# Attention core regrouped by head quad: score steps of one matmul per PSUM bank, both query-set pairs summed in one output bank, seven-deep probability ring

A Trainium2 kernel in raw Bass, reviewed for correctness before it was run.

## The reference

~~~python
import numpy as np
import jax
import jax.numpy as jnp
def _softmax(x, axis=-1):
    return jax.nn.softmax(x, axis=axis)
def _gelu(x):
    return jax.nn.gelu(x, approximate=True)
def _silu(x):
    return jax.nn.silu(x)
def _sigmoid(x):
    return jax.nn.sigmoid(x)
def _layernorm(x, axis=-1, eps=1e-05):
    m = jnp.mean(x, axis=axis, keepdims=True)
    v = jnp.var(x, axis=axis, keepdims=True)
    return (x - m) / jnp.sqrt(v + eps)
def _scatter_add(tgt, idx, src, axis=0):
    return tgt.at[idx].add(src)
def _segment_sum(src, seg, n):
    return jax.ops.segment_sum(src, seg, n)
kernel_name = 'mk_hybrid_d1_jaxref_r8_02353d'
def setup_inputs(seed: int=0):
    np.random.seed(seed)
    _w = jnp.asarray
    def _L0_attn_a_setup():
        import jax, jax.numpy as jnp
        import numpy as np
        B, L, D_MODEL, D_STATE = (8, 512, 128, 64)
        key = jax.random.key(seed)
        k1, k2, k3, k4 = jax.random.split(key, 4)
        u = jax.random.normal(k1, (B, L, D_MODEL), dtype=jnp.float32)
        A_log = jnp.log(jnp.arange(1, D_STATE + 1, dtype=jnp.float32))
        D = jax.random.normal(k2, (D_MODEL,), dtype=jnp.float32)
        C_re = jax.random.normal(k3, (D_MODEL, D_STATE), dtype=jnp.float32)
        C_im = jax.random.normal(k4, (D_MODEL, D_STATE), dtype=jnp.float32)
        log_dt = jnp.log(jnp.full((D_MODEL,), 0.01, dtype=jnp.float32))
        return {'u': u, 'A_log': A_log, 'D': D, 'C_re': C_re, 'C_im': C_im, 'log_dt': log_dt}
    _L0_attn_a_in = _L0_attn_a_setup()
    def _L0_attn_b_setup():
        import math
        import jax, jax.numpy as jnp
        import numpy as np
        N_EMBD = 128
        N_HEAD = 16
        N_QUERY_SETS = 4
        B, T = (8, 128)
        key = jax.random.key(seed)
        kx, kw1, kw2 = jax.random.split(key, 3)
        C = N_EMBD
        x = jax.random.normal(kx, (B, T, C), dtype=jnp.float32)
        W_attn = jax.random.normal(kw1, ((N_QUERY_SETS + 2) * C, C), dtype=jnp.float32) * (1.0 / math.sqrt(C))
        W_proj = jax.random.normal(kw2, (C, N_QUERY_SETS * C), dtype=jnp.float32) * (1.0 / math.sqrt(N_QUERY_SETS * C))
        return {'x': x, 'W_attn': W_attn, 'W_proj': W_proj}
    _L0_attn_b_in = _L0_attn_b_setup()
    def _L0_ffn_setup():
        import jax, jax.numpy as jnp
        import numpy as np
        D_MODEL = 128
        NUM_EXPERTS = 8
        TOP_K = 2
        B, S = (4, 256)
        key = jax.random.key(seed)
        ks = jax.random.split(key, 7)
        scale_in = 1.0 / np.sqrt(D_MODEL)
        scale_hid = 1.0 / np.sqrt(2 * D_MODEL)
        return {'x': jax.random.normal(ks[0], (B, S, D_MODEL), dtype=jnp.float32), 'Wg': jax.random.normal(ks[1], (D_MODEL, NUM_EXPERTS), dtype=jnp.float32) * scale_in, 'bg': jnp.zeros((NUM_EXPERTS,), dtype=jnp.float32), 'W1': jax.random.normal(ks[2], (NUM_EXPERTS, D_MODEL, 2 * D_MODEL), dtype=jnp.float32) * scale_in, 'b1': jnp.zeros((NUM_EXPERTS, 2 * D_MODEL), dtype=jnp.float32), 'W2': jax.random.normal(ks[3], (NUM_EXPERTS, 2 * D_MODEL, D_MODEL), dtype=jnp.float32) * scale_hid, 'b2': jnp.zeros((NUM_EXPERTS, D_MODEL), dtype=jnp.float32)}
    _L0_ffn_in = _L0_ffn_setup()
    _d = {'L0_attn_a_u': _L0_attn_a_in['u'], 'L0_attn_a_A_log': _L0_attn_a_in['A_log'], 'L0_attn_a_D': _L0_attn_a_in['D'], 'L0_attn_a_C_re': _L0_attn_a_in['C_re'], 'L0_attn_a_C_im': _L0_attn_a_in['C_im'], 'L0_attn_a_log_dt': _L0_attn_a_in['log_dt'], 'L0_attn_b_W_attn': _L0_attn_b_in['W_attn'], 'L0_attn_b_W_proj': _L0_attn_b_in['W_proj'], 'L0_ffn_Wg': _L0_ffn_in['Wg'], 'L0_ffn_bg': _L0_ffn_in['bg'], 'L0_ffn_W1': _L0_ffn_in['W1'], 'L0_ffn_b1': _L0_ffn_in['b1'], 'L0_ffn_W2': _L0_ffn_in['W2'], 'L0_ffn_b2': _L0_ffn_in['b2']}
    _x0 = _d['L0_attn_a_u']
    _d['L0_attn_a_u'] = jax.random.normal(jax.random.fold_in(jax.random.key(seed), 1), (16, 256, 128), dtype=_x0.dtype)
    del _x0
    return _d
def reference(L0_attn_a_u, L0_attn_a_A_log, L0_attn_a_D, L0_attn_a_C_re, L0_attn_a_C_im, L0_attn_a_log_dt, L0_attn_b_W_attn, L0_attn_b_W_proj, L0_ffn_Wg, L0_ffn_bg, L0_ffn_W1, L0_ffn_b1, L0_ffn_W2, L0_ffn_b2):
    def _L0_attn_a_ref(u, A_log, D, C_re, C_im, log_dt):
        import jax, jax.numpy as jnp
        import numpy as np
        B, L, D_MODEL, D_STATE = (8, 512, 128, 64)
        L_ = u.shape[1]
        dt = jnp.exp(log_dt)
        A = -jnp.exp(A_log)
        t = jnp.arange(L_, dtype=u.dtype)
        at = dt[:, None, None] * A[None, None, :] * t[None, :, None]
        K = jnp.einsum('mn,mln->ml', C_re, jnp.exp(at))
        u_f = jnp.fft.rfft(u.transpose(0, 2, 1), n=2 * L_)
        k_f = jnp.fft.rfft(K, n=2 * L_)
        y = jnp.fft.irfft(u_f * k_f, n=2 * L_)[..., :L_]
        return y.transpose(0, 2, 1) + u * D
    def _L0_attn_b_ref(x, W_attn, W_proj):
        import math
        import jax, jax.numpy as jnp
        import numpy as np
        N_EMBD = 128
        N_HEAD = 16
        N_QUERY_SETS = 4
        B, T = (8, 128)
        Bz, Tz, C = x.shape
        hd = C // N_HEAD
        scale = 1.0 / math.sqrt(hd)
        qkv = x @ W_attn.T
        parts = jnp.split(qkv, N_QUERY_SETS + 2, axis=-1)
        k = parts[-2].reshape(Bz, Tz, N_HEAD, hd).transpose(0, 2, 1, 3)
        v = parts[-1].reshape(Bz, Tz, N_HEAD, hd).transpose(0, 2, 1, 3)
        causal = jnp.tril(jnp.ones((Tz, Tz), dtype=bool))
        outs = []
        for g in range(N_QUERY_SETS):
            q = parts[g].reshape(Bz, Tz, N_HEAD, hd).transpose(0, 2, 1, 3)
            att = jnp.einsum('bhqd,bhkd->bhqk', q, k) * scale
            att = jnp.where(causal, att, -jnp.inf)
            att = jax.nn.softmax(att, axis=-1)
            y = jnp.einsum('bhqk,bhkd->bhqd', att, v)
            outs.append(y.transpose(0, 2, 1, 3).reshape(Bz, Tz, C))
        combined = jnp.concatenate(outs, axis=-1)
        return combined @ W_proj.T
    def _L0_ffn_ref(x, Wg, bg, W1, b1, W2, b2):
        import jax, jax.numpy as jnp
        import numpy as np
        D_MODEL = 128
        NUM_EXPERTS = 8
        TOP_K = 2
        B, S = (4, 256)
        Bb, Ss, D = x.shape
        E = Wg.shape[1]
        xf = x.reshape(-1, D)
        logits = xf @ Wg + bg
        probs = jax.nn.softmax(logits, axis=-1)
        w, idx = jax.lax.top_k(probs, TOP_K)
        w = w / jnp.sum(w, axis=-1, keepdims=True)
        comb = jnp.sum(jax.nn.one_hot(idx, E, dtype=xf.dtype) * w[..., None], axis=1)
        h = jax.nn.relu(jnp.einsum('nd,edh->enh', xf, W1) + b1[:, None, :])
        y = jnp.einsum('enh,ehd->end', h, W2) + b2[:, None, :]
        out = jnp.einsum('end,ne->nd', y, comb)
        return out.reshape(Bb, Ss, D)
    x = L0_attn_a_u
    x = x + _L0_attn_a_ref(_layernorm(x, axis=-1), L0_attn_a_A_log, L0_attn_a_D, L0_attn_a_C_re, L0_attn_a_C_im, L0_attn_a_log_dt)
    x = x + _L0_ffn_ref(_layernorm(x, axis=-1), L0_ffn_Wg, L0_ffn_bg, L0_ffn_W1, L0_ffn_b1, L0_ffn_W2, L0_ffn_b2)
    x = x + _L0_attn_b_ref(_layernorm(x, axis=-1), L0_attn_b_W_attn, L0_attn_b_W_proj)
    x = x + _L0_ffn_ref(_layernorm(x, axis=-1), L0_ffn_Wg, L0_ffn_bg, L0_ffn_W1, L0_ffn_b1, L0_ffn_W2, L0_ffn_b2)
    return x
_drawn_inputs = setup_inputs
def setup_inputs(seed=0):
    import zlib
    import numpy as np
    out = dict(_drawn_inputs(seed))
    spreads = {'L0_attn_a_log_dt': (-4.605170249938965, 0.2),
     'L0_ffn_bg': (0.0, 0.8),
     'L0_ffn_b1': (0.0, 0.8),
     'L0_ffn_b2': (0.0, 0.8)}
    factors = {}
    for name, (base, spread) in spreads.items():
        noise = np.random.default_rng([zlib.crc32(name.encode()), seed]).standard_normal(out[name].shape)
        drawn = base * np.exp(spread * noise) if base else spread * noise
        out[name] = jnp.asarray(drawn.astype(out[name].dtype))
    for name, factor in factors.items():
        out[name] = (out[name] * factor).astype(out[name].dtype)
    return out
~~~

## The kernel before

This version passed the check below.

Parts that the change does not touch are left out, as marked.

~~~python
import math
from contextlib import ExitStack
from dataclasses import dataclass
import numpy as np
import concourse.bass as bass
from concourse import mybir
F32 = mybir.dt.float32
F16 = mybir.dt.float16
U32 = mybir.dt.uint32
I32 = mybir.dt.int32
ALU = mybir.AluOpType
ACT = mybir.ActivationFunctionType
AX_X = mybir.AxisListType.X
P = 128
BATCH, SEQ, D = 16, 256, 128
HALVES = SEQ // P
TILES = BATCH * HALVES
STATES = 64
EXPERTS, HIDDEN = 8, 256
HBLK = HIDDEN // P
HEADS, SETS = 16, 4
HD = D // HEADS
EPS = 1e-5
FREQ = 2 * SEQ
BANK = 512
CONV_BATCHES = 4
CONV_CHUNKS = BATCH // CONV_BATCHES
CONV_TILES = CONV_BATCHES * HALVES
FFN_TILES = 4
FFN_CHUNKS = TILES // FFN_TILES
CH = FFN_TILES * P
QUADS, LANES = 4, 4
SLOT = 32
SCALE = 1.0 / math.sqrt(HD)
PAIRS = SETS // 2
TILE = 3 * BANK
GROUPS = QUADS * PAIRS
STEPS_B = 2 * GROUPS
TURNS = GROUPS // 2
PROBS = 6
WEIGH_LAG = 4
KEYS, SWAPPED = SETS, SETS + 1
RDEN_MIN, RDEN_MAX = 1e-15, 1e25
MASKED = -1e38
WSCALE = 64.0
W_MIN, W_MAX, B1_MAX = 2.0 ** -3, 2.0 ** 7, 2.0 ** 13
PRODUCTS = ((0, 0), (0, 1), (1, 0))
HRING = 4
LAG = 2
ERING = 8
ROWS = 2 * LANES * HD
def dft_constants():
    n = np.arange(SEQ)
    f = np.arange(SEQ)
    ang = 2.0 * np.pi * np.outer(f, n) / FREQ
# ... lines 56 to 64 left out
    weight[0] = 1.0 / FREQ
    inverse = np.concatenate([weight * cos, np.concatenate([nyq[None] / FREQ, (weight * sin)[1:]])])
    def by_sample(m):
        return np.ascontiguousarray(m.T.reshape(HALVES, P, m.shape[0]).transpose(1, 0, 2)).astype(np.float32)
    inv = np.ascontiguousarray(inverse.reshape(4, P, SEQ).transpose(1, 0, 2)).astype(np.float32)
    return by_sample(forward), by_sample(taps), inv
def shape_constants():
    forward, taps, inverse = dft_constants()
    k = np.arange(P)[:, None]
    return {
        "c_forward": forward,
        "c_taps": taps,
        "c_inverse": inverse,
        "c_ramp": np.tile(np.arange(SEQ, dtype=np.float32), (P, 1)),
        "c_eye": np.eye(P, dtype=np.float32),
        "c_masked": np.stack([np.where(np.arange(SEQ)[None, :] <= k + P * h, 0.0, MASKED) for h in range(HALVES)],
                             axis=1).astype(np.float32),
        "c_expert": np.tile(np.arange(EXPERTS, dtype=np.float32), (P, FFN_TILES, 1)),
# ... lines 83 to 86 left out
def build_in(nc, dr, out, ctx):
    def sb(name, shape, dt=F32, of=ctx):
        return of.enter_context(nc.sbuf_tensor(name, shape, dt))
    def sem(name):
        return ctx.enter_context(nc.semaphore(name))
    psum = ctx.enter_context(nc.psum_tensor("psum", [P, 8 * BANK], F32))
# ... lines 93 to 129 left out
    with ExitStack() as own:
# ... lines 131 to 135 left out
        w1_whole = sb("w1_whole", [P, EXPERTS, HIDDEN], of=own)
        w2_whole = sb("w2_whole", [P, EXPERTS * HBLK, D], of=own)
        neg_a, dt, z = sb("neg_a", [P, STATES], of=own), sb("dt", [P, 1], of=own), sb("z", [P, STATES], of=own)
        decay = sb("decay", [P, ERING, SEQ], of=own)
        chain = sb("chain", [P, 2, SEQ], of=own)
        spread = sb("spread", [P, ERING, P], of=own)
        ktap = sb("ktap", [P, HALVES, D], of=own)
        khat = sb("khat", [P, 5, D], of=own)
        prod = sb("prod", [P, 2, 4, BANK], of=own)
        yhat = sb("yhat", [P, 2, 4, BANK], of=own)
    with ExitStack() as own:
        at_x = sb("at_x", [P, 2, 2, SEQ], F16, of=own)
        parts = sb("parts", [P, 2, 2, SETS + 2, SEQ], F16, of=own)
        qstack = sb("qstack", [P, 2, QUADS, SETS, SEQ], F16, of=own)
        kstack = sb("kstack", [P, 2, QUADS, SEQ], F16, of=own)
        vstack = sb("vstack", [P, 2, HALVES, HEADS, SLOT], of=own)
        with ExitStack() as inner:
            sb("prob_first_steps", [P, 2, TILE], of=inner)
            hidden_first = sb("hidden_first", [P, HRING, HBLK, CH], of=inner)
            hidden_parts_first = sb("hidden_parts_first", [P, HRING, 2, HBLK, CH], F16, of=inner)
        prob = sb("prob", [P, PROBS, TILE], of=own)
        o_tok = sb("o_tok", [P, 2, BANK], of=own)
        o_norm = sb("o_norm", [P, PAIRS, 2 * 2 * LANES, SLOT], of=own)
        rden = sb("rden", [P, TURNS, 2 * 2 * LANES, 2], of=own)
        o_rows = sb("o_rows", [P, PAIRS, HALVES, 2, P], of=own)
    with ExitStack() as own:
        hidden_second = sb("hidden_second", [P, HRING, HBLK, CH], of=own)
        hidden_parts_second = sb("hidden_parts_second", [P, HRING, 2, HBLK, CH], F16, of=own)
    with ExitStack() as own:
        hidden_whole = sb("hidden_whole", [P, HRING, HBLK, CH], of=own)
        gen_w1 = sb("gen_w1", [P, EXPERTS, HIDDEN], of=own)
        gen_w2 = sb("gen_w2", [P, EXPERTS * HBLK, D], of=own)
    with ExitStack() as own:
        gen_xt = sb("gen_xt", [P, SEQ], of=own)
        gen_qk = sb("gen_qk", [P, SETS + 1, SEQ], of=own)
        gen_v = sb("gen_v", [P, HALVES, D], of=own)
        q_h, k_h = sb("gen_q_head", [HD, SETS, SEQ], of=own), sb("gen_k_head", [HD, SEQ], of=own)
        v_h = sb("gen_v_head", [P, HALVES, HD], of=own)
        gen_masked = sb("gen_masked", [P, HALVES, SEQ], of=own)
        raw = sb("gen_scores", [P, SETS, HALVES, SEQ], of=own)
# ... lines 176 to 178 left out
        turned_w = sb("gen_turned", [P, SETS, 4 * P], of=own)
        o_h = sb("gen_out", [P, SETS * HALVES, HD], of=own)
        gen_tok, gen_rows = sb("gen_out_tokens", [P, SETS * D], of=own), sb("gen_out_rows", [P, SETS * P], of=own)
    BH = BATCH * HEADS
    kept_x = nc.dram_tensor("kept_x", [P, TILES, D], F32, kind="Internal").ap()
    scratch = nc.dram_tensor("qk_parts", [2, ROWS, QUADS, SETS + 2, SEQ], F16, kind="Internal").ap()
    dq = nc.dram_tensor("gen_q", [BH, SETS, HD, SEQ], F32, kind="Internal").ap()
    dk = nc.dram_tensor("gen_k", [BH, HD, SEQ], F32, kind="Internal").ap()
    dv = nc.dram_tensor("gen_v_rows", [BH, SEQ, HD], F32, kind="Internal").ap()
    do = nc.dram_tensor("gen_o", [BH, SETS, SEQ, HD], F32, kind="Internal").ap()
# ... lines 189 to 191 left out
    w2_rows = dr["L0_ffn_W2"].rearrange("e (k p) d -> p (e k) d", p=P)
    s_small, s_forward, s_dft, s_w1, s_w2, s_expw, s_attw = (sem(n) for n in (
        "landed_small", "landed_forward", "landed_dft", "landed_w1", "landed_w2", "landed_expert_rows",
        "landed_attn_weights"))
    s_x = [sem(f"landed_x{i}") for i in range(CONV_CHUNKS)]
    s_kept, s_stored = sem("kept_x_stored"), sem("out_stored")
    SMALL, DFT, EXPW, ATTW = 6 * 16, 2 * 16, 5 * 16, 2 * 16
    @dataclass
# ... lines 200 to 205 left out
    def new_norm(tag):
        return Norm(*(sem(f"{tag}_{n}") for n in ("bn_stats", "bn_aggr", "var_eps", "rstd", "normed")))
    conv_norm, expert_norm, mixed_norm = new_norm("conv"), new_norm("expert"), new_norm("mixed")
    half_ready = sem("minus_half_set")
    dt_ready, z_ready, decayed, spread_up, chained, tapped, skip_added = (sem(n) for n in (
        "neg_a_dt", "z_ready", "decayed", "spread_ready", "chained", "tapped", "skip_added"))
    ktap_copied, khat_up, khat_copied = sem("ktap_copied"), sem("khat_up"), sem("khat_copied")
    scaled, high_cut, low_cut = (sem(n) for n in ("weights_scaled", "high_cut", "low_cut"))
    transformed, multiplied, combined, inverted, conv_out = (sem(n) for n in (
        "transformed", "multiplied", "combined", "inverted", "conv_out"))
    xt_up, xt_copied, xt_high, xt_low, logit_up, routed, gap_exp = (sem(n) for n in (
        "xt_up", "xt_copied", "xt_high", "xt_low", "logits_up", "routed", "gap_exp"))
    combt_up, combt_copied, base_up, based = (sem(n) for n in ("comb_t_up", "comb_t_copied", "base_up", "based"))
    hid_up, relued, low_first, low_second, down_up, accum = (sem(n) for n in (
        "hidden_up", "relued", "low_first_half", "low_second_half", "down_up", "accumulated"))
    STEPS = 12
    STACK = 2 * 2 * LANES * 16
    ranged, range_up, counted, count_up, judged = (sem(n) for n in (
        "weight_ranged", "weight_range_up", "counted", "count_up", "judged"))
    zeroed, at_up, at_high, at_low, qkv_up, hi_done, lo_done, v_up, v_copied = (sem(n) for n in (
        "v_zeroed", "at_x_up", "at_x_high", "at_x_low", "qkv_up", "qk_high", "qk_low", "v_up", "v_copied"))
    s_parts = [sem(f"parts_stored{i}") for i in range(2)]
    s_stack = [sem(f"stack_landed{i}") for i in range(2)]
    third_free, scored, exped, masked, weighed = (sem(n) for n in (
        "third_bank_free", "scored", "exped", "masked", "weighed"))
    turned, inverted_den, o_normed, rows_up, in_count, projected, attn_done = (sem(n) for n in (
        "out_turned", "den_inverted", "out_normed", "rows_turned", "range_counted", "projected", "attn_done"))
    g_stream, g_weights = sem("gen_stream_landed"), sem("gen_weights_landed")
    g_pe, g_act, g_dve, g_dma = (sem(n) for n in ("gen_tensor", "gen_scalar", "gen_vector", "gen_dma"))
    l_in, l_p, l_v, l_t, l_a, l_out = (sem(n) for n in (
        "loop_loads", "loop_tensor", "loop_vector", "loop_inverse", "loop_scalar", "loop_stores"))
    IN, PEN, VN, AN, OUTN = 16 * (2 + HALVES), 3, 5, 2, 16 * SETS
    @dataclass
    class Experts:
        at: int
        whole: bool
        x: object
        y: object
        hidden: object
        hidden_parts: object
# ... lines 246 to 248 left out
    second = Experts(FFN_CHUNKS, False, stream, mixed, hidden_second, hidden_parts_second, w1, w2)
    gen_first = Experts(2 * FFN_CHUNKS, True, stream, mixed, hidden_whole, None, gen_w1, gen_w2)
    gen_second = Experts(3 * FFN_CHUNKS, True, stream, mixed, hidden_whole, None, gen_w1, gen_w2)
    def vector_norm_stats(e, norm, i, x, t0, n):
        for t in range(t0, t0 + n):
# ... lines 254 to 259 left out
    def gpsimd_norm_rstd(e, norm, i, t0, n):
        e.wait_ge(norm.agg, i + 1)
        e.tensor_scalar(vareps[:, t0:t0 + n], meanvar[:, t0:t0 + n, 1], EPS, None, ALU.add).then_inc(norm.eps, 1)
        e.wait_ge(norm.eps, i + 1)
        e.tensor_tensor(rstd[:, t0:t0 + n], vareps[:, t0:t0 + n], minus_half[:, t0:t0 + n], ALU.pow)\
         .then_inc(norm.rstd, 1)
    def vector_norm_out(e, norm, i, x, t0, n):
        e.wait_ge(norm.rstd, i + 1)
        for t in range(t0, t0 + n):
            last = e.tensor_scalar(normed[:, t, :], x[:, t, :], meanvar[:, t, 0:1], rstd[:, t:t + 1],
                                   ALU.subtract, ALU.mult)
        last.then_inc(norm.out, 1)
    def vector_conv_stats(e, ch):
# ... lines 273 to 311 left out
    FORWARD_AT = (26, 34, 42, 50)
# ... lines 313 to 330 left out
    def vector_taps(e):
        e.wait_ge(dt_ready, 1)
        e.tensor_scalar(z[:], neg_a[:], dt[:, 0:1], -1.0, ALU.mult, ALU.mult).then_inc(z_ready, 1)
        e.wait_ge(s_small, SMALL)
        for n in range(STATES):
# ... lines 336 to 342 left out
            if n % 2:
# ... lines 344 to 348 left out
                else:
                    e.wait_ge(chained, j - 1)
                    e.scalar_tensor_tensor(out=chain[:, j % 2, :], in0=decay[:, r, :], scalar=c_re[:, n:n + 1],
                                           in1=chain[:, j % 2, :], op0=ALU.mult, op1=ALU.add).then_inc(chained, 1)
            else:
                if n >= ERING:
                    e.wait_ge(tapped, (n - ERING) // 2 + 1)
                e.tensor_scalar(spread[:, r, :], eye[:], c_re[:, n:n + 1], None, ALU.mult).then_inc(spread_up, 1)
        e.wait_ge(chained, STATES // 2)
        e.tensor_tensor(chain[:, 0, 0:1], chain[:, 0, 0:1], skip_d[:], ALU.add).then_inc(skip_added, 1)
# ... lines 359 to 384 left out
    CUTS = [(flat, [cut[:, k].rearrange("p e h -> p (e h)") for k in range(2)])
            for flat, cut in ((w1_flat, w1), (w2_flat, w2), (qkv_flat, wqkv_parts))]
    def scalar_cut_weights(e):
        for i, (whole, landed) in enumerate(((w1_flat, s_w1), (w2_flat, s_w2))):
            e.wait_ge(landed, 16)
            e.mul(whole, whole, WSCALE).then_inc(scaled, 1)
            e.wait_ge(scaled, i + 1)
            e.copy(CUTS[i][1][0], whole).then_inc(high_cut, 1)
        e.wait_ge(s_attw, ATTW)
        e.mul(qkv_flat, wqkv[:], WSCALE).then_inc(scaled, 1)
        e.wait_ge(scaled, 3)
        e.copy(CUTS[2][1][0], qkv_flat).then_inc(high_cut, 1)
# ... lines 397 to 403 left out
    FORWARD_ORDER = (0, 2, 1, 3)
# ... lines 405 to 446 left out
    def vector_residual(e, ch):
        for h in range(HALVES):
            e.wait_ge(inverted, HALVES * ch + h + 1)
            half = stream[:, ch * CONV_TILES:(ch + 1) * CONV_TILES, :].rearrange("p (b h) m -> p h b m", h=HALVES)[:, h]
            e.tensor_tensor(half, bank(4 + h).rearrange("p (b m) -> p b m", m=D), half, ALU.add).then_inc(conv_out, 1)
    def bias_bank(m, ch):
        return bank(6) if m is second and ch == 0 else bank(7)
# ... lines 454 to 483 left out
    def tensor_logits(e, m, ch):
# ... lines 485 to 488 left out
        if n:
            e.wait_ge(based, n)
        for i in range(FFN_TILES):
            last = e.matmul(bias_bank(m, ch)[:, i * EXPERTS:(i + 1) * EXPERTS], xt[:, s, i * P:(i + 1) * P], wg[:], start=True,
# ... lines 493 to 513 left out
    def vector_combine(e, m, ch):
# ... lines 515 to 518 left out
        e.wait_ge(gap_exp, n + 1)
        e.tensor_scalar(wpair[:, s, 1, :], gap[:, s, :], 1.0, None, ALU.add).then_inc(routed, 1)
        e.wait_ge(routed, at + 6)
        e.reciprocal(wpair[:, s, 0, :], wpair[:, s, 1, :]).then_inc(routed, 1)
        e.wait_ge(routed, at + 7)
        e.tensor_tensor(wpair[:, s, 1, :], wpair[:, s, 0, :], gap[:, s, :], ALU.mult).then_inc(routed, 1)
        for k in range(2):
            last = e.tensor_tensor(pick[:, s, k], expert_no[:],
# ... lines 527 to 538 left out
        e.wait_ge(routed, at + 11)
        e.tensor_scalar(comb_y[:, s], comb[:, s], 1.0 if m.whole else 1.0 / WSCALE, None, ALU.mult).then_inc(routed, 1)
    def tensor_comb_t(e, m, ch):
        n, s = m.at + ch, ch % 2
# ... lines 543 to 563 left out
    def vector_base(e, m, ch):
# ... lines 565 to 567 left out
        e.tensor_tensor(m.y[:, t0:t0 + FFN_TILES, :], bias_bank(m, ch).rearrange("p (t m) -> p t m", m=D),
                        m.x[:, t0:t0 + FFN_TILES, :], ALU.add).then_inc(based, 1)
    def tensor_up(e, m, ch, ex):
        s, i = ch % 2, (m.at + ch) * EXPERTS + ex
# ... lines 572 to 574 left out
        for k in range(HBLK):
# ... lines 576 to 579 left out
            if m.whole:
                e.matmul(bank(u % 4), m.w1[:, ex, cols], xt[:, s, :], start=True, stop=True).then_inc(hid_up, 1)
            else:
                for n, (w_part, x_part) in enumerate(PRODUCTS):
# ... lines 584 to 630 left out
    def vector_accumulate(e, m, ch, ex):
        s, i, t0 = ch % 2, (m.at + ch) * EXPERTS + ex, ch * FFN_TILES
        e.wait_ge(down_up, i + 1)
        if ex == 0:
            e.wait_ge(based, m.at + ch + 1)
        else:
            e.wait_ge(accum, i)
# ... lines 638 to 645 left out
    TAIL = [divmod(FFN_CHUNKS * EXPERTS - LAG + i, EXPERTS) for i in range(LAG)]
# ... lines 647 to 654 left out
    RANGE_STEPS = EXPERTS + 3
    def vector_range(e, step):
# ... lines 657 to 671 left out
        elif step == EXPERTS + 2:
            e.wait_ge(ranged, EXPERTS + 2)
            e.tensor_scalar(within[:, 0:3], extents[:, 0:3], W_MIN * WSCALE, None, ALU.is_ge).then_inc(ranged, 1)
            e.wait_ge(ranged, EXPERTS + 3)
            e.scalar_tensor_tensor(out=within[:, 0:3], in0=extents[:, 0:3], scalar=W_MAX * WSCALE, in1=within[:, 0:3],
                                   op0=ALU.is_le, op1=ALU.mult)
            e.tensor_scalar(within[:, 3:4], extents[:, 3:4], B1_MAX, None, ALU.is_le).then_inc(ranged, 1)
            e.wait_ge(ranged, EXPERTS + 4)
            e.reduce_sum(extents[:, 0:1], within[:], AX_X).then_inc(ranged, 1)
            e.wait_ge(ranged, EXPERTS + 5)
            e.tensor_scalar(bad_weights[:], extents[:, 0:1], 3.5, None, ALU.is_lt).then_inc(ranged, 1)
    def tensor_range(e):
        e.wait_ge(based, 2 * FFN_CHUNKS)
        e.wait_ge(ranged, EXPERTS + 1)
        for n in range(4):
# ... lines 687 to 690 left out
    def tensor_at_x(e, b):
        e.wait_ge(mixed_norm.out, HALVES * b // FFN_TILES + 1)
        if b == 0:
            e.wait_ge(based, FFN_CHUNKS - 1)
        elif b == 2:
            e.wait_ge(lo_done, 6)
        else:
            e.wait_ge(v_copied, max(1, b - 1))
        for h in range(HALVES):
            last = e.transpose(bank(at_bank(b))[:, h * P:(h + 1) * P], normed[:, HALVES * b + h, :], eye[:])
# ... lines 701 to 740 left out
    def qk_source(b, j):
        if j < 2:
            return bank(qkv_bank(b, j)).rearrange("p (g t) -> p g t", t=SEQ)
        return bank(qkv_bank(b, j))[:, 0:SEQ].rearrange("p (a t) -> p a t", a=1).to_broadcast([P, 2, SEQ])
    def scalar_qk_high(e, b, j):
        e.wait_ge(qkv_up, 3 * b + j + 1)
        e.mul(qk_places(b, j, 0), qk_source(b, j), 1.0 / WSCALE).then_inc(hi_done, 1)
    def vector_qk_high(e, b, j):
        e.wait_ge(qkv_up, 3 * b + j + 1)
        if j == 0:
            e.wait_ge(s_parts[b % 2], 64 * (b // 2))
        e.tensor_scalar(qk_places(b, j, 0), qk_source(b, j), 1.0 / WSCALE, None, ALU.mult).then_inc(hi_done, 1)
    def vector_qk_low(e, b, j):
        e.wait_ge(hi_done, 3 * b + j + 1)
        high = qk_places(b, j, 0) if j < 2 else parts[:, b % 2, 0, KEYS:KEYS + 1, :].to_broadcast([P, 2, SEQ])
        e.scalar_tensor_tensor(out=qk_places(b, j, 1), in0=qk_source(b, j), scalar=1.0 / WSCALE, in1=high, op0=ALU.mult,
                               op1=ALU.subtract).then_inc(lo_done, 1)
    def sync_stack(e, b):
        s = b % 2
        e.wait_ge(lo_done, 3 * (b + 1))
        if b >= 2:
            e.wait_ge(s_stack[s], STACK * (b // 2))
        for c in range(QUADS):
            e.dma_start(scratch[s].rearrange("(p h) c g t -> p h c (g t)", h=2)[:, :, c],
                        parts[c * SLOT:(c + 1) * SLOT, s].rearrange("p h g t -> p h (g t)")).then_inc(s_parts[s], 16)
        e.wait_ge(s_parts[s], 64 * (b // 2 + 1))
        if b >= 2:
            e.wait_ge(scored, STEPS_B * (b - 1))
        for lane in range(LANES):
            rows = scratch[s, 2 * HD * lane:2 * HD * (lane + 1)]
            for twice in range(2):
                at = slice(SLOT * lane + 2 * HD * twice, SLOT * lane + 2 * HD * (twice + 1))
                e.dma_start(qstack[at, s].rearrange("p c g t -> p c (g t)"),
                            rows[:, :, 0:SETS, :].rearrange("p c g t -> p c (g t)")).then_inc(s_stack[s], 16)
                e.dma_start(kstack[at, s], rows[:, :, KEYS + twice, :]).then_inc(s_stack[s], 16)
    def tensor_v(e, b):
        s = b % 2
        if b == 0:
            e.wait_ge(combt_copied, FFN_CHUNKS)
        elif b + 1 < BATCH:
            e.wait_ge(lo_done, 3 * (b + 2))
        else:
            e.wait_ge(attn_done, BATCH - 2)
        for h in range(HALVES):
            for i, (w_part, x_part) in enumerate(PRODUCTS):
                last = e.matmul(bank(6)[:, h * P:(h + 1) * P], at_x[:, s, x_part, h * P:(h + 1) * P],
                                wqkv_parts[:, w_part, SETS + 1, :], start=(i == 0), stop=(i == len(PRODUCTS) - 1))
        last.then_inc(v_up, 1)
    def v_places(b, i):
        return vstack[:, b % 2].rearrange("p h (o i l) r -> p (h o) i l r", i=2, l=LANES)[
            :, :, i, :, 2 * HD * i:2 * HD * i + HD]
    def v_source(i):
        return bank(6)[:, 0:HALVES * D].rearrange("p (o i l d) -> p o i l d", i=2, l=LANES, d=HD)[:, :, i]
    def scalar_v_first(e):
        e.wait_ge(v_up, 1)
        e.wait_ge(zeroed, 3)
        for i in range(2):
            last = e.mul(v_places(0, i), v_source(i), 1.0 / WSCALE)
        last.then_inc(v_copied, 1)
    def vector_v(e, b):
        e.wait_ge(v_up, b + 1)
        if b >= 2:
            e.wait_ge(weighed, GROUPS * (b - 1))
        for i in range(2):
            last = e.tensor_scalar(v_places(b, i), v_source(i), 1.0 / WSCALE, None, ALU.mult)
        last.then_inc(v_copied, 1)
    def step_of(n):
        b, g, half = n // STEPS_B, n // 2 % GROUPS, n % 2
        return b, g, 2 * (g // 4) + g % 2, g // 2 % 2, half
    def tensor_scores(e, n):
        b, g, c, pair, half = step_of(n)
        s, to = b % 2, psum[:, TILE * (n % 2):TILE * (n % 2 + 1)]
        if n >= 2:
            e.wait_ge(exped, n - 1)
        elif n == 1:
            e.wait_ge(accum, EXPERTS * FFN_CHUNKS)
        else:
            e.wait_ge(relued, HBLK * EXPERTS * FFN_CHUNKS)
        if n % STEPS_B == 0:
            e.wait_ge(s_stack[s], STACK * (b // 2 + 1))
        def operands(j):
            at = slice(SLOT * (2 * half + j), SLOT * (2 * half + j + 1))
            return kstack[at, s, c], qstack[at, s, c, 2 * pair:2 * pair + 2, :]
        def first_keys(j):
            k, q = operands(j)
            return e.matmul(to[:, j * BANK:(j + 1) * BANK], k[:, 0:P], q.rearrange("p g (h q) -> p h g q", q=P),
                            start=True, stop=True)
        def second_keys(j):
            k, q = operands(j)
            return e.matmul(to[:, 2 * BANK + j * SEQ:2 * BANK + (j + 1) * SEQ], k[:, P:SEQ], q[:, :, P:SEQ], start=True,
                            stop=True)
        second_keys(0).then_inc(third_free, 1)
        first_keys(1)
        first_keys(0)
        e.wait_ge(third_free, n + 1)
        second_keys(1).then_inc(scored, 1)
    def scalar_exp(e, n):
        if n >= PROBS:
            e.wait_ge(weighed, (n - PROBS) // 2 + 1)
        e.wait_ge(scored, n + 1)
        e.activation(prob[:, n % PROBS, :], psum[:, TILE * (n % 2):TILE * (n % 2 + 1)], ACT.Exp, scale=SCALE)\
         .then_inc(exped, 1)
    def gpsimd_mask(e, n):
        blocks = prob[:, n % PROBS, :].rearrange("p (n g q) -> p n g q", g=2, q=P)
        e.wait_ge(exped, n + 1)
        for diagonal in (blocks[:, 0:3:2], blocks[:, 4:6]):
            e.affine_select(diagonal, diagonal, [[0, 2], [0, 2], [1, P]], ALU.is_ge, 0.0, base=0, channel_multiplier=-1)\
             .then_inc(masked, 1)
    def tensor_weigh(e, n):
        gi, keys = divmod(n, 2)
        b, g, c, _, _ = step_of(n)
        to = bank(7)
        if keys == 0:
            if g == 0:
                e.wait_ge(v_copied, b + 1)
            if gi == 0:
                e.wait_ge(based, FFN_CHUNKS)
            elif gi % 2 == 0:
                e.wait_ge(turned, gi // 2)
        e.wait_ge(masked, 4 * (gi + 1) - 1 + keys)
        for lane in range(LANES):
            p = prob[:, (2 * gi + lane // 2) % PROBS, :]
            j = lane % 2
            out_, ins = ((to, p[:, j * BANK:(j + 1) * BANK]) if keys == 0 else
                         (to[:, SEQ:2 * SEQ], p[:, 2 * BANK + j * SEQ:2 * BANK + (j + 1) * SEQ]))
            last = e.matmul(out_[SLOT * lane:SLOT * (lane + 1)], vstack[:, b % 2, keys, c * LANES + lane, :], ins,
                            start=(keys == 0 and gi % 2 == 0), stop=(keys == 1 and gi % 2 == 1))
        if keys == 1:
            last.then_inc(weighed, 1)
    def vector_turn(e, t):
        b, _, c, pair, _ = step_of(4 * t)
        o, r, at = c // 2, t % 2, t % TURNS
        e.wait_ge(weighed, 2 * t + 2)
        e.transpose(o_tok[:, r, :], bank(7)).then_inc(turned, 1)
        heads = o_tok[:, r, :].rearrange("p (n i r) -> p n i r", i=2, r=2 * HD)
        e.wait_ge(turned, t + 1)
        e.reciprocal(rden[:, at], heads[:, :, :, HD]).then_inc(inverted_den, 1)
        e.wait_ge(inverted_den, t + 1)
        e.tensor_tensor(o_norm[:, pair, :, 2 * HD * o:2 * HD * (o + 1)].rearrange("p n (i d) -> p n i d", i=2),
                        heads[:, :, :, 0:HD],
                        rden[:, at].rearrange("p n (i a) -> p n i a", a=1).to_broadcast([P, 2 * 2 * LANES, 2, HD]),
                        ALU.mult).then_inc(o_normed, 1)
    def vector_rows(e, b):
        e.wait_ge(o_normed, TURNS * (b + 1))
        if b:
            e.wait_ge(projected, b)
        e.transpose(o_rows[:].rearrange("p a h k t -> p (a h k t)"), o_norm[:].rearrange("p a n r -> p (a n r)"))\
         .then_inc(rows_up, 1)
        rd = rden[:].rearrange("p g n i -> p (g n i)")
        if b == 0:
            e.wait_ge(zeroed, 3)
        else:
            e.wait_ge(in_count, 2 * b)
        e.scalar_tensor_tensor(out=in_bounds[:], in0=rd, scalar=RDEN_MIN, in1=in_bounds[:], op0=ALU.is_ge, op1=ALU.mult)\
         .then_inc(in_count, 1)
        e.wait_ge(in_count, 2 * b + 1)
        e.scalar_tensor_tensor(out=in_bounds[:], in0=rd, scalar=RDEN_MAX, in1=in_bounds[:], op0=ALU.is_le, op1=ALU.mult)\
         .then_inc(in_count, 1)
    def project_bank(b):
        return bank(6) if b + 1 < BATCH else bank(7)
    def tensor_project(e, b):
        e.wait_ge(rows_up, b + 1)
        if b + 3 < BATCH:
            e.wait_ge(lo_done, 3 * (b + 3) + 2)
        elif b + 3 == BATCH:
            e.wait_ge(v_copied, BATCH - 1)
        elif b + 2 == BATCH:
            e.wait_ge(combt_copied, FFN_CHUNKS + 1)
        else:
            e.wait_ge(turned, BATCH * TURNS)
        for h in range(HALVES):
            for g in range(SETS):
                last = e.matmul(project_bank(b)[:, h * P:(h + 1) * P], o_rows[:, g // 2, h, g % 2, :], wproj[:, g, :],
                                start=(g == 0), stop=(g == SETS - 1))
        last.then_inc(projected, 1)
    def vector_attended(e, b):
        tiles = slice(HALVES * b, HALVES * (b + 1))
        e.wait_ge(projected, b + 1)
        if b == 0:
            e.wait_ge(s_kept, 16 * CONV_CHUNKS)
        e.tensor_tensor(stream[:, tiles, :], project_bank(b)[:, 0:SEQ].rearrange("p (h m) -> p h m", h=HALVES),
                        mixed[:, tiles, :], ALU.add).then_inc(attn_done, 1)
    def vector_count_rows(e):
        e.wait_ge(in_count, 2 * BATCH)
        e.reduce_sum(good[:, 1:2], in_bounds[:], AX_X).then_inc(counted, 1)
# ... lines 926 to 932 left out
    def vector_judge(e):
        e.wait_ge(counted, 2)
        e.tensor_scalar(bad_scores[:], good[0:1, 0:1], float(P * P) - 0.5, None, ALU.is_lt)\
         .then_inc(judged, 1)
        e.wait_ge(ranged, EXPERTS + 6)
# ... lines 938 to 1104 left out
                    if ex == 1:
                        vector_at_x_low(e, 0)
                    elif ex in (2, 3, 4):
                        vector_qk_low(e, 0, ex - 2)
                if ch == FFN_CHUNKS - 1:
                    if ex == 1:
                        vector_at_x_low(e, 1)
                    elif ex in (2, 3, 4):
                        vector_qk_low(e, 1, ex - 2)
        for due in TAIL:
            vector_accumulate(e, first, *due)
    def gpsimd_first(e):
        e.wait_ge(conv_out, HALVES * CONV_CHUNKS)
        e.memset(vstack[:], 0.0).then_inc(zeroed, 1)
        e.wait_ge(zeroed, 1)
        ones = vstack[:].rearrange("p s h (o i l) r -> p (s h o) i l r", i=2, l=LANES)
        for i in range(2):
            last = e.memset(ones[:, :, i, :, 2 * HD * i + HD:2 * HD * i + HD + 1], 1.0)
        last.then_inc(zeroed, 1)
        e.memset(in_bounds[:], 1.0).then_inc(zeroed, 1)
        for ch in range(FFN_CHUNKS):
            for ex in range(EXPERTS):
                gpsimd_low(e, first, ch, ex)
                gpsimd_ahead(e, ch, ex)
                if ch + 1 < FFN_CHUNKS:
                    gpsimd_route(e, first, ch + 1, routing_step(ch + 1, ex))
                if ch in (1, 2) and ex == 2:
                    gpsimd_mixed_rstd(e, ch - 1)
    def tensor_second(e):
        tensor_weigh(e, LAST - 4)
        tensor_weigh(e, LAST - 3)
        e.wait_ge(exped, LAST)
        tensor_up(e, second, 0, 0)
        tensor_weigh(e, LAST - 2)
        tensor_up(e, second, 0, 1)
        tensor_weigh(e, LAST - 1)
        for ch in range(FFN_CHUNKS):
            for ex in range(EXPERTS):
# ... lines 1143 to 1148 left out
                if ch + 1 < FFN_CHUNKS:
                    if (ch + 1, ex) == (1, 2):
                        e.wait_ge(based, FFN_CHUNKS + 1)
                    if (ch + 1, ex) == (1, 3):
                        e.wait_ge(attn_done, BATCH)
# ... lines 1154 to 1159 left out
    def scalar_second(e):
        e.wait_ge(scored, LAST)
        for ch in range(FFN_CHUNKS):
            for ex in range(EXPERTS):
# ... lines 1164 to 1207 left out
    LAST = BATCH * STEPS_B
    STARTS = [divmod(n, STEPS_B) for n in range(LAST)]
    def tensor_beside(e, b, at):
# ... lines 1211 to 1218 left out
        if b + 1 == BATCH:
            if at == 0:
                e.wait_ge(v_copied, BATCH)
                tensor_xt(e, second, 0)
            elif at == 4:
# ... lines 1224 to 1296 left out
    MAIN = 2 * FFN_CHUNKS * EXPERTS
    GEN = 3 * FFN_CHUNKS * EXPERTS
    WROTE = 16 * (SETS + 1 + HALVES)
# ... lines 1300 to 1334 left out
    def sync_general(e):
# ... lines 1336 to 1341 left out
        for b in range(BATCH):
            heads = slice(b * HEADS, (b + 1) * HEADS)
            e.wait_ge(g_act, 2 * (b + 1))
            for g in range(SETS):
                e.dma_start(dq[heads, g], gen_qk[:, g, :]).then_inc(g_dma, 16)
            e.dma_start(dk[heads], gen_qk[:, SETS, :]).then_inc(g_dma, 16)
            for h in range(HALVES):
                e.dma_start(dv[heads, h * P:(h + 1) * P, :].rearrange("n t d -> t n d"),
                            gen_v[:, h, :].rearrange("t (n d) -> t n d", d=HD)).then_inc(g_dma, 16)
        e.wait_ge(g_dma, 16 + WROTE * BATCH)
        e.sem_inc(l_out, 1)
# ... lines 1353 to 1364 left out
        for t in range(TILES):
# ... lines 1366 to 1368 left out
            for n in range(HEADS):
                e.dma_start(
                    gen_tok[:].rearrange("p (g l c d) -> p g l c d", g=SETS, l=LANES, d=HD)[:, :, n % LANES, n // LANES, :],
                    do[b * HEADS + n, :, h * P:(h + 1) * P, :].rearrange("g t d -> t g d")).then_inc(g_dma, 16)
        e.wait_ge(g_dve, TILES)
        e.dma_start(gen_w1[:], w1_rows).then_inc(g_weights, 16)
# ... lines 1375 to 1378 left out
    def tensor_general(e):
# ... lines 1380 to 1420 left out
        for t in range(TILES):
            e.wait_ge(g_dma, 16 + WROTE * BATCH + 16 * HEADS * (t + 1))
            for g in range(SETS):
                last = e.transpose(psum[:, g * P:(g + 1) * P], gen_tok[:, g * D:(g + 1) * D], eye[:])
# ... lines 1425 to 1432 left out
    def scalar_general(e):
# ... lines 1434 to 1447 left out
        with e.Fori(0, BH) as i:
# ... lines 1449 to 1453 left out
            e.wait_ge(l_p, i * PEN + 2)
            e.copy(turned_w[:].rearrange("p g n -> p (g n)"), psum[:, SETS * BANK:2 * SETS * BANK]).then_inc(l_a, 1)
        for t in range(TILES):
            e.wait_ge(g_pe, 2 * BATCH + 2 * t + 1)
# ... lines 1458 to 1460 left out
    def vector_general(e):
# ... lines 1462 to 1464 left out
        with e.Fori(0, BH) as i:
# ... lines 1466 to 1472 left out
            e.wait_ge(l_v, i * VN + 2)
            e.tensor_scalar(shift[:], peak[:], -SCALE, None, ALU.mult).then_inc(l_v, 1)
            e.wait_ge(l_a, i * AN + 1)
            e.reciprocal(inv_total[:], total[:]).then_inc(l_t, 1)
            e.wait_ge(l_t, i + 1)
            e.tensor_tensor(weights[:], weights[:], inv_total[:].rearrange("p (n a) -> p n a", a=1).to_broadcast(
                [P, SETS * HALVES, SEQ]), ALU.mult).then_inc(l_v, 1)
            e.wait_ge(l_p, i * PEN + 3)
            e.tensor_copy(o_h[:], psum[:, 0:SETS * HALVES * HD].rearrange("p (n d) -> p n d", d=HD)).then_inc(l_v, 1)
        for t in range(TILES):
            e.wait_ge(g_pe, 2 * BATCH + 2 * t + 2)
            e.tensor_tensor(stream[:, t, :], psum[:, BANK:BANK + D], mixed[:, t, :], ALU.add).then_inc(g_dve, 1)
        e.wait_ge(g_dve, TILES)
        vector_general_experts(e, gen_second)
# ... lines 1487 to 1540 left out
OUT_SHAPE = (BATCH, SEQ, D)
def kernel(**inputs):
# ... lines 1543 to 1553 left out
    dr = {k: nc.dram_tensor(k, a.shape, mybir.dt.from_np(a.dtype), kind="ExternalInput").ap()
          for k, a in arrays.items()}
    out = nc.dram_tensor("out", OUT_SHAPE, F32, kind="ExternalOutput").ap()
# ... lines 1557 to 1560 left out
~~~

## The change

The change lays out each quad of four heads as twelve full PSUM banks in four score steps, so every bank holds one 512-column matmul and the wait between two row tiles sharing a bank goes away. Second-half keys are scored against all four query sets at once. In the weighted sum, one 32-column window into a padded value stack is moved by 16 columns to put pair 0 in rows 0–15 and pair 1 in rows 16–31 of a lane, so one turn per quad yields both pairs. The masks, semaphore counts and ring depth follow the new order.

~~~diff
--- before.py
+++ after.py
@@ -33,12 +33,16 @@
 SLOT = 32
 SCALE = 1.0 / math.sqrt(HD)
 PAIRS = SETS // 2
 TILE = 3 * BANK
-GROUPS = QUADS * PAIRS
-STEPS_B = 2 * GROUPS
-TURNS = GROUPS // 2
-PROBS = 6
+BOTH = None
+STEPS_Q = (((0, 0, 0), (1, 0, 0), (2, 1, BOTH)),
+           ((2, 0, 0), (3, 0, 0), (0, 1, BOTH)),
+           ((1, 1, BOTH), (3, 1, BOTH), (0, 0, 1)),
+           ((1, 0, 1), (2, 0, 1), (3, 0, 1)))
+SUMS_Q = ((0, 0, 1), (1, 0, 2), (1, 1, 2), (0, 1, 3))
+STEPS_B = 4 * QUADS
+PROBS = 7
 WEIGH_LAG = 4
 KEYS, SWAPPED = SETS, SETS + 1
 RDEN_MIN, RDEN_MAX = 1e-15, 1e25
 MASKED = -1e38
@@ -147,17 +151,17 @@
         at_x = sb("at_x", [P, 2, 2, SEQ], F16, of=own)
         parts = sb("parts", [P, 2, 2, SETS + 2, SEQ], F16, of=own)
         qstack = sb("qstack", [P, 2, QUADS, SETS, SEQ], F16, of=own)
         kstack = sb("kstack", [P, 2, QUADS, SEQ], F16, of=own)
-        vstack = sb("vstack", [P, 2, HALVES, HEADS, SLOT], of=own)
+        vstack = sb("vstack", [P, 2, HALVES, 2 * HD + HEADS * SLOT], of=own)
         with ExitStack() as inner:
             sb("prob_first_steps", [P, 2, TILE], of=inner)
             hidden_first = sb("hidden_first", [P, HRING, HBLK, CH], of=inner)
             hidden_parts_first = sb("hidden_parts_first", [P, HRING, 2, HBLK, CH], F16, of=inner)
         prob = sb("prob", [P, PROBS, TILE], of=own)
         o_tok = sb("o_tok", [P, 2, BANK], of=own)
         o_norm = sb("o_norm", [P, PAIRS, 2 * 2 * LANES, SLOT], of=own)
-        rden = sb("rden", [P, TURNS, 2 * 2 * LANES, 2], of=own)
+        rden = sb("rden", [P, QUADS, 2 * 2 * LANES, 2], of=own)
         o_rows = sb("o_rows", [P, PAIRS, HALVES, 2, P], of=own)
     with ExitStack() as own:
         hidden_second = sb("hidden_second", [P, HRING, HBLK, CH], of=own)
         hidden_parts_second = sb("hidden_parts_second", [P, HRING, 2, HBLK, CH], F16, of=own)
@@ -225,10 +229,10 @@
     zeroed, at_up, at_high, at_low, qkv_up, hi_done, lo_done, v_up, v_copied = (sem(n) for n in (
         "v_zeroed", "at_x_up", "at_x_high", "at_x_low", "qkv_up", "qk_high", "qk_low", "v_up", "v_copied"))
     s_parts = [sem(f"parts_stored{i}") for i in range(2)]
     s_stack = [sem(f"stack_landed{i}") for i in range(2)]
-    third_free, scored, exped, masked, weighed = (sem(n) for n in (
-        "third_bank_free", "scored", "exped", "masked", "weighed"))
+    scored, exped, masked, weighed = (sem(n) for n in (
+        "scored", "exped", "masked", "weighed"))
     turned, inverted_den, o_normed, rows_up, in_count, projected, attn_done = (sem(n) for n in (
         "out_turned", "den_inverted", "out_normed", "rows_turned", "range_counted", "projected", "attn_done"))
     g_stream, g_weights = sem("gen_stream_landed"), sem("gen_weights_landed")
     g_pe, g_act, g_dve, g_dma = (sem(n) for n in ("gen_tensor", "gen_scalar", "gen_vector", "gen_dma"))
@@ -785,31 +789,25 @@
             for i, (w_part, x_part) in enumerate(PRODUCTS):
                 last = e.matmul(bank(6)[:, h * P:(h + 1) * P], at_x[:, s, x_part, h * P:(h + 1) * P],
                                 wqkv_parts[:, w_part, SETS + 1, :], start=(i == 0), stop=(i == len(PRODUCTS) - 1))
         last.then_inc(v_up, 1)
-    def v_places(b, i):
-        return vstack[:, b % 2].rearrange("p h (o i l) r -> p (h o) i l r", i=2, l=LANES)[
-            :, :, i, :, 2 * HD * i:2 * HD * i + HD]
-    def v_source(i):
-        return bank(6)[:, 0:HALVES * D].rearrange("p (o i l d) -> p o i l d", i=2, l=LANES, d=HD)[:, :, i]
+    def v_places(b):
+        return vstack[:, b % 2, :, 2 * HD:].rearrange("p h (n r) -> p h n r", r=SLOT)[:, :, :, 0:HD]
+    def v_source():
+        return bank(6)[:, 0:HALVES * D].rearrange("p (h n d) -> p h n d", n=HEADS, d=HD)
     def scalar_v_first(e):
         e.wait_ge(v_up, 1)
         e.wait_ge(zeroed, 3)
-        for i in range(2):
-            last = e.mul(v_places(0, i), v_source(i), 1.0 / WSCALE)
-        last.then_inc(v_copied, 1)
+        e.mul(v_places(0), v_source(), 1.0 / WSCALE).then_inc(v_copied, 1)
     def vector_v(e, b):
         e.wait_ge(v_up, b + 1)
         if b >= 2:
-            e.wait_ge(weighed, GROUPS * (b - 1))
-        for i in range(2):
-            last = e.tensor_scalar(v_places(b, i), v_source(i), 1.0 / WSCALE, None, ALU.mult)
-        last.then_inc(v_copied, 1)
+            e.wait_ge(weighed, STEPS_B * (b - 1))
+        e.tensor_scalar(v_places(b), v_source(), 1.0 / WSCALE, None, ALU.mult).then_inc(v_copied, 1)
     def step_of(n):
-        b, g, half = n // STEPS_B, n // 2 % GROUPS, n % 2
-        return b, g, 2 * (g // 4) + g % 2, g // 2 % 2, half
+        return n // STEPS_B, n // 4 % QUADS, n % 4
     def tensor_scores(e, n):
-        b, g, c, pair, half = step_of(n)
+        b, c, t = step_of(n)
         s, to = b % 2, psum[:, TILE * (n % 2):TILE * (n % 2 + 1)]
         if n >= 2:
             e.wait_ge(exped, n - 1)
         elif n == 1:
@@ -817,72 +815,75 @@
         else:
             e.wait_ge(relued, HBLK * EXPERTS * FFN_CHUNKS)
         if n % STEPS_B == 0:
             e.wait_ge(s_stack[s], STACK * (b // 2 + 1))
-        def operands(j):
-            at = slice(SLOT * (2 * half + j), SLOT * (2 * half + j + 1))
-            return kstack[at, s, c], qstack[at, s, c, 2 * pair:2 * pair + 2, :]
-        def first_keys(j):
-            k, q = operands(j)
-            return e.matmul(to[:, j * BANK:(j + 1) * BANK], k[:, 0:P], q.rearrange("p g (h q) -> p h g q", q=P),
-                            start=True, stop=True)
-        def second_keys(j):
-            k, q = operands(j)
-            return e.matmul(to[:, 2 * BANK + j * SEQ:2 * BANK + (j + 1) * SEQ], k[:, P:SEQ], q[:, :, P:SEQ], start=True,
+        for i, (lane, keys, pair) in enumerate(STEPS_Q[t]):
+            at = slice(SLOT * lane, SLOT * (lane + 1))
+            if keys == 0:
+                queries = qstack[at, s, c, 2 * pair:2 * pair + 2, :].rearrange("p g (h q) -> p h g q", q=P)
+            else:
+                queries = qstack[at, s, c, :, P:SEQ]
+            last = e.matmul(to[:, i * BANK:(i + 1) * BANK], kstack[at, s, c, keys * P:(keys + 1) * P], queries, start=True,
                             stop=True)
-        second_keys(0).then_inc(third_free, 1)
-        first_keys(1)
-        first_keys(0)
-        e.wait_ge(third_free, n + 1)
-        second_keys(1).then_inc(scored, 1)
+        last.then_inc(scored, 1)
     def scalar_exp(e, n):
         if n >= PROBS:
-            e.wait_ge(weighed, (n - PROBS) // 2 + 1)
+            q, t = divmod(n - PROBS, 4)
+            e.wait_ge(weighed, 4 * q + (3 if t < 2 else 4))
         e.wait_ge(scored, n + 1)
         e.activation(prob[:, n % PROBS, :], psum[:, TILE * (n % 2):TILE * (n % 2 + 1)], ACT.Exp, scale=SCALE)\
          .then_inc(exped, 1)
     def gpsimd_mask(e, n):
+        t = n % 4
         blocks = prob[:, n % PROBS, :].rearrange("p (n g q) -> p n g q", g=2, q=P)
         e.wait_ge(exped, n + 1)
-        for diagonal in (blocks[:, 0:3:2], blocks[:, 4:6]):
-            e.affine_select(diagonal, diagonal, [[0, 2], [0, 2], [1, P]], ALU.is_ge, 0.0, base=0, channel_multiplier=-1)\
-             .then_inc(masked, 1)
+        if t < 2:
+            e.affine_select(blocks[:, 0:3:2], blocks[:, 0:3:2], [[0, 2], [0, 2], [1, P]], ALU.is_ge, 0.0, base=0,
+                            channel_multiplier=-1)
+            e.affine_select(blocks[:, 4:6], blocks[:, 4:6], [[0, 2], [0, 2], [1, P]], ALU.is_ge, 0.0, base=0,
+                            channel_multiplier=-1).then_inc(masked, 1)
+        elif t == 2:
+            e.affine_select(blocks[:, 0:5], blocks[:, 0:5], [[0, 5], [0, 2], [1, P]], ALU.is_ge, 0.0, base=0,
+                            channel_multiplier=-1).then_inc(masked, 1)
+        else:
+            e.affine_select(blocks[:, 0:5:2], blocks[:, 0:5:2], [[0, 3], [0, 2], [1, P]], ALU.is_ge, 0.0, base=0,
+                            channel_multiplier=-1).then_inc(masked, 1)
+    def weights_of(n, lane, keys, pair):
+        t, i = next((t, i) for t, banks in enumerate(STEPS_Q) for i, held in enumerate(banks)
+                    if held[:2] == (lane, keys) and held[2] in (pair, BOTH))
+        ring = prob[:, (n + t) % PROBS, i * BANK:(i + 1) * BANK]
+        return ring if keys == 0 else ring[:, pair * SEQ:(pair + 1) * SEQ]
     def tensor_weigh(e, n):
-        gi, keys = divmod(n, 2)
-        b, g, c, _, _ = step_of(n)
-        to = bank(7)
-        if keys == 0:
-            if g == 0:
-                e.wait_ge(v_copied, b + 1)
-            if gi == 0:
-                e.wait_ge(based, FFN_CHUNKS)
-            elif gi % 2 == 0:
-                e.wait_ge(turned, gi // 2)
-        e.wait_ge(masked, 4 * (gi + 1) - 1 + keys)
+        b, c, t = step_of(n)
+        keys, pair, needs = SUMS_Q[t]
+        if n % STEPS_B == 0:
+            e.wait_ge(v_copied, b + 1)
+        if n == 0:
+            e.wait_ge(based, FFN_CHUNKS)
+        elif t == 0:
+            e.wait_ge(turned, n // 4)
+        e.wait_ge(masked, n - t + needs + 1)
+        to = bank(7) if keys == 0 else bank(7)[:, SEQ:2 * SEQ]
         for lane in range(LANES):
-            p = prob[:, (2 * gi + lane // 2) % PROBS, :]
-            j = lane % 2
-            out_, ins = ((to, p[:, j * BANK:(j + 1) * BANK]) if keys == 0 else
-                         (to[:, SEQ:2 * SEQ], p[:, 2 * BANK + j * SEQ:2 * BANK + (j + 1) * SEQ]))
-            last = e.matmul(out_[SLOT * lane:SLOT * (lane + 1)], vstack[:, b % 2, keys, c * LANES + lane, :], ins,
-                            start=(keys == 0 and gi % 2 == 0), stop=(keys == 1 and gi % 2 == 1))
-        if keys == 1:
-            last.then_inc(weighed, 1)
+            first = SLOT * (c * LANES + lane) + 2 * HD * (1 - pair)
+            last = e.matmul(to[SLOT * lane:SLOT * (lane + 1)], vstack[:, b % 2, keys, first:first + SLOT],
+                            weights_of(n - t, lane, keys, pair), start=(t == 0), stop=(t == 3))
+        last.then_inc(weighed, 1)
     def vector_turn(e, t):
-        b, _, c, pair, _ = step_of(4 * t)
-        o, r, at = c // 2, t % 2, t % TURNS
-        e.wait_ge(weighed, 2 * t + 2)
+        b, c, _ = step_of(4 * t)
+        r = t % 2
+        e.wait_ge(weighed, 4 * (t + 1))
         e.transpose(o_tok[:, r, :], bank(7)).then_inc(turned, 1)
-        heads = o_tok[:, r, :].rearrange("p (n i r) -> p n i r", i=2, r=2 * HD)
+        heads = o_tok[:, r, :].rearrange("p (n i r) -> p n i r", i=PAIRS, r=2 * HD)
         e.wait_ge(turned, t + 1)
-        e.reciprocal(rden[:, at], heads[:, :, :, HD]).then_inc(inverted_den, 1)
+        e.reciprocal(rden[:, c], heads[:, :, :, HD]).then_inc(inverted_den, 1)
         e.wait_ge(inverted_den, t + 1)
-        e.tensor_tensor(o_norm[:, pair, :, 2 * HD * o:2 * HD * (o + 1)].rearrange("p n (i d) -> p n i d", i=2),
+        e.tensor_tensor(o_norm[:, :, :, HD * c:HD * (c + 1)].rearrange("p i n d -> p n i d"),
                         heads[:, :, :, 0:HD],
-                        rden[:, at].rearrange("p n (i a) -> p n i a", a=1).to_broadcast([P, 2 * 2 * LANES, 2, HD]),
+                        rden[:, c].rearrange("p n (i a) -> p n i a", a=1).to_broadcast([P, 2 * 2 * LANES, PAIRS, HD]),
                         ALU.mult).then_inc(o_normed, 1)
     def vector_rows(e, b):
-        e.wait_ge(o_normed, TURNS * (b + 1))
+        e.wait_ge(o_normed, QUADS * (b + 1))
         if b:
             e.wait_ge(projected, b)
         e.transpose(o_rows[:].rearrange("p a h k t -> p (a h k t)"), o_norm[:].rearrange("p a n r -> p (a n r)"))\
          .then_inc(rows_up, 1)
@@ -906,9 +907,9 @@
             e.wait_ge(v_copied, BATCH - 1)
         elif b + 2 == BATCH:
             e.wait_ge(combt_copied, FFN_CHUNKS + 1)
         else:
-            e.wait_ge(turned, BATCH * TURNS)
+            e.wait_ge(turned, BATCH * QUADS)
         for h in range(HALVES):
             for g in range(SETS):
                 last = e.matmul(project_bank(b)[:, h * P:(h + 1) * P], o_rows[:, g // 2, h, g % 2, :], wproj[:, g, :],
                                 start=(g == 0), stop=(g == SETS - 1))
@@ -1116,12 +1117,10 @@
     def gpsimd_first(e):
         e.wait_ge(conv_out, HALVES * CONV_CHUNKS)
         e.memset(vstack[:], 0.0).then_inc(zeroed, 1)
         e.wait_ge(zeroed, 1)
-        ones = vstack[:].rearrange("p s h (o i l) r -> p (s h o) i l r", i=2, l=LANES)
-        for i in range(2):
-            last = e.memset(ones[:, :, i, :, 2 * HD * i + HD:2 * HD * i + HD + 1], 1.0)
-        last.then_inc(zeroed, 1)
+        ones = vstack[:, :, :, 2 * HD:].rearrange("p s h (n r) -> p s h n r", r=SLOT)
+        e.memset(ones[:, :, :, :, HD:HD + 1], 1.0).then_inc(zeroed, 1)
         e.memset(in_bounds[:], 1.0).then_inc(zeroed, 1)
         for ch in range(FFN_CHUNKS):
             for ex in range(EXPERTS):
                 gpsimd_low(e, first, ch, ex)
~~~

## The check

The check is the build for the chip, then a run in the instruction-level simulator with its race detector on. The run must end, and the outputs must be finite and agree with the reference within bounds. The ways it can end:

A. it passes
B. a data race: two accesses to the same memory (SBUF, PSUM or DRAM) that nothing orders, a PSUM bank conflict among them
C. a semaphore race: a wait that different increments can meet, or an increment or clear that is not ordered with a wait and can change what the wait sees
D. deadlock or hang: instructions wait on each other for ever, whether the build finds the cycle, the simulator stops, or the run times out
E. NaN or inf turns up in an output or on the way
F. wrong values: finite, but they differ from the reference by more than the check allows
G. a read of memory that was never written or still holds another tile's data, or an access out of bounds
H. the build refuses the kernel: no space, an operand or instruction that the hardware rules do not allow, or a check of the builder such as low-precision accumulation
I. the chip stops the program with an error

## The review, before the run

**Coverage of scores.** `STEPS_Q` holds 12 entries. Keys 0, pair 0 has lanes 0, 1 (step 0) and 2, 3 (step 1). Keys 0, pair 1 has lane 0 (step 2) and 1, 2, 3 (step 3). Keys 1 has lane 2 (step 0), 0 (step 1), 1 and 3 (step 2). Nothing is missing or doubled, and every bank receives 512 columns, so `scalar_exp` reads no unwritten PSUM.

**PSUM banks.** Within a step, different row tiles write different banks. The hazard behind `third_free`, two row tiles writing one bank (the Trainium skill, "PSUM — Partial Sum Buffer"), is therefore gone. Reuse two steps later waits on `exped, n - 1`. The increment on the last matmul covers the earlier two, as in the old code.

**Masks.** A keys-0 bank is `[h, g, q]`, with only its first 256-block diagonal. A keys-1 bank has both diagonal.
- Steps 0 and 1 need blocks 0, 2, 4, 5: `0:3:2` and `4:6`.
- Step 2 needs 0–4: `0:5`.
- Step 3 needs 0, 2, 4: `0:5:2`.

For t<2 only the second select increments `masked`. The same engine runs both in order, and the earlier `ones` memset pair used the same idiom.

**Weigh waits.** `masked >= n - t + needs + 1` means the mask of step base+needs is done. Sum 0 reads steps 0–1, sums 1 and 2 read keys-1 banks of steps 0–2, and sum 3 reads steps 2–3. `needs` = 1, 2, 2, 3 is exact.

**Probability ring.** Steps 0 and 1 are last read by sum 2, hence 4q+3. Steps 2 and 3 are last read by sum 3, hence 4q+4. With seven slots, exp(n) needs at worst weigh(n-5), when n-7 is a multiple of 4. A lag of four, confirmed by the tail starting at `tensor_weigh(e, LAST - 4)`, puts that before scores(n). At the end, exp(255) needs `weighed` 251, meaning weigh(250), already issued.

**Deadlock.** Only weigh(4q+1) became stricter, needing mask(4q+2) instead of mask(4q+1). The worst distance, n+1, already existed for even n. weigh(253) needs mask(254), which needs exp(254) and `weighed` 248. No cycle is visible.

**Value stack.** Rows are 16+512 columns, and head n starts at 16+32n with its one at offset 8. Pair 0 reads from 32n+16, giving values in rows 0–7 and the sum in row 8. Pair 1 reads from 32n: 16 zeros, then values at 16–23 and the sum at 24. The last window ends at 528, in bounds. Neighbouring columns are zeroed by `e.memset(vstack[:], 0.0)`. `zeroed` still reaches 3. `vector_v` waits 16(b-1), all sums of batch b-2.

**Accumulation.** Sum 0 starts all 512 columns per quadrant. Sums 1 and 2 add to columns 256–511, and sum 3 stops over the whole bank. `vector_turn` waits 4(t+1), and the next start waits `turned, n // 4`.

**Output layout.** The turned row is `(n, pair, 16)`. Writing `HD * c` equals the old 16·o+8·i for c=2o+i. `rden` keeps 4·16·2 = 128 values, so the range count is unchanged. `BATCH * QUADS` = 64 equals the old product.

**Overlay.** `prob` grows from 36,864 to 43,008 bytes, and `vstack` by 256. Slots 0 and 1 still lie under `prob_first_steps`. Slots 2–6 and `o_tok` overlap the first hidden rings, but scores(1) waits `accum` 64, so later exps follow every expert read.

**Shapes.** Vector operands have at most three free dimensions. The `ones` memset has four, one of size 1, within the 4-D operand layout.

**Least trust:** SBUF space. The attention scope grows about 6.3 KiB, and the persistent allocations are not shown; a rough sum still fits. Stale uses of `GROUPS` or `TURNS` in hidden lines cannot be excluded.

A 84%, B 3%, C 1%, D 3%, E 1%, F 2%, G 1%, H 5%, I 0%.

Forecast: A.

## The result

The version passed the check. It also gave the right result on a Trainium2 chip.

## Why

**Probability ring.** `prob` has `PROBS = 7` slots. `scalar_exp` overwrites slot n % 7, which held step m = n − 7. Steps 0 and 1 of a quad hold keys-0 banks for sum 0 and one keys-1 bank each, read by sums 1 and 2, so the last reader is sum 2, the third increment. Steps 2 and 3 are last read by sum 3, the fourth.

`e.wait_ge(weighed, 4 * q + (3 if t < 2 else 4))` states exactly this. `weighed` now rises once per sum, so the earlier formula `(n - PROBS) // 2 + 1` would have asked for only 1 at n = 7. That wait alone would then no longer have covered sums 1 and 2, which read the third bank of slot 0 (not run; the order of scores and sums on TensorE, among the lines left out, might still have covered them).

**Masks against sums.** Each step now increments `masked` once, 256 in all. Sum 0 of a quad reads steps 0 and 1, sums 1 and 2 read steps 0 to 2, and sum 3 reads steps 2 and 3. With `needs` 1, 2, 2, 3 the wait `n - t + needs + 1` reaches 256 at the last sum, exactly the total. A `needs` of 1 for sum 1 would have let it read two unmasked banks of step 2 (not run).

**Mask shapes.** A keys-0 bank has its diagonal only in its first 256 columns, a keys-1 bank in both halves. The selects cover blocks 0, 2, 4, 5 in steps 0 and 1, blocks 0 to 4 in step 2, and blocks 0, 2, 4 in step 3. These match `STEPS_Q`. Exchanging a keys-1 bank with a keys-0 bank inside a step without changing the slices would have left future keys unmasked and so given wrong values (not run).

**Score banks.** Before, two row tiles wrote the third bank of a step, and `third_free` held the second matmul back. Now each bank of a step has a single matmul, `to[:, i * BANK:(i + 1) * BANK]`. The same three banks come back two steps later, behind `e.wait_ge(exped, n - 1)`. So removing the semaphore leaves no pair of row tiles unordered in one bank.

**Sliding value window.** A lane's window starts at 32·head + 16 for pair 0 and at 32·head for pair 1. Pair 0 puts values in rows 0–7 and the ones column in row 8, with zeros in 16–31. Pair 1 puts zeros in 0–15, values in 16–23 and the sum in 24. Both can therefore add into one PSUM region.

This rests on the zeros from `e.memset(vstack[:], 0.0)`, on the 16 padding columns before head 0, and on `v_places` touching only `0:HD` of each 32 columns. Without the padding, head 0's values would have no zero columns before them for pair 1.

**Accumulation and turn.** Sum 0 starts all 512 columns of bank 7 in each lane's quadrant. Sums 1 and 2 add to columns 256–511, and sum 3 adds to all. `vector_turn` waits for `4 * (t + 1)` and the next quad's sum 0 for `turned, n // 4`. Writing at `HD * c` puts each head quad at the same columns as before, since 16·(c // 2) + 8·(c % 2) = 8c.

**Value buffer reuse.** `e.wait_ge(weighed, STEPS_B * (b - 1))` covers all 16 sums of each batch up to b − 2. With the old constant 8 this wait could have been met before all sums of batch b − 2 were done (not run).

**Overlaid memory.** Slots 0 and 1 lie in the space reserved by `prob_first_steps`, if allocation is stack-like as the nesting suggests. Later slots fall on the first expert rings. `scores(1)` waits for `accum` at 64 before `exp(2)` can run.

**Not settled.** The exact interleaving of scores and sums in the main loop is among the lines left out; the pass shows that it closed no cycle and that the race detector reported nothing. No run isolates one of these waits, no timing is shown, and nothing shows whether the fallback path ran.

## On a chip

The check counts a PSUM bank conflict among the races, but a simulator pass is not a run under real timing. By the Trainium skill, "PSUM — Partial Sum Buffer", two engines or two row tiles that meet in one bank and quadrant raise an error or silently give wrong data on the chip. For its score banks the new code relies on one matmul per bank in a step and on the `exped` wait, and the run on a Trainium2 chip gave the right result.

## The review in hindsight

The forecast was right. The deciding step was listing the readers of every probability bank: "Steps 0 and 1 are last read by sum 2, hence 4q+3. Steps 2 and 3 are last read by sum 3, hence 4q+4", together with "`needs` = 1, 2, 2, 3 is exact". Those two counts close both the race and the unmasked-read suspicion. The window arithmetic closed the value question in the same way.

One statement is slightly off: "Only weigh(4q+1) became stricter". The old sum at 4q waited for `masked` at 8q + 3, which is only the first of two selects of step 4q + 1. The new wait needs that step's single increment, which follows its second select. Sum 4q is thus a little stricter too, though the extra wait hangs on the same `exped` value and adds no cycle.

The space worry, "a rough sum still fits", was stated without its numbers; the build settled it, as it did stale uses of `GROUPS` or `TURNS` in code that the build executes.

## What to carry to other kernels

When work is regrouped so that one buffer slot serves several later consumers, write down each bank's last reader and derive the release count from that, because an old formula can be too weak once its semaphore counts a finer unit. Recount each wait against the total number of increments at the last trip. When a semaphore is removed, name the hazard it guarded and show that the new layout cannot form it. When one padded buffer is read through shifted windows, check which columns must stay zero and that no later write touches them.
